# A change to a kernel

A Trainium2 kernel in raw Bass. Each change is traced through the code before it is run; then its result is given, and at the end why.

## The inputs

From the reference program:

~~~python
kernel_name = 'mk_adj_ffn_d1_adj_r2_86e5a4'
~~~

The reference program's inputs, by name, type and shape:

~~~text
x: float32 [512, 128]
adj: int32 [512, 512]
L0_gnn_h_neigh: float32 [512, 128]
L0_gnn_Wq: float32 [128, 128]
L0_gnn_bq: float32 [128]
L0_gnn_Wk: float32 [128, 128]
L0_gnn_bk: float32 [128]
L0_gnn_Wv: float32 [128, 128]
L0_gnn_bv: float32 [128]
L0_gnn_Wo: float32 [128, 128]
L0_gnn_bo: float32 [128]
L0_gnn_E: float32 [2, 128]
L0_ffn_Wr: float32 [128, 8]
L0_ffn_br: float32 [8]
L0_ffn_ln_g: float32 [8, 128]
L0_ffn_ln_b: float32 [8, 128]
L0_ffn_W1: float32 [8, 128, 512]
L0_ffn_b1: float32 [8, 512]
L0_ffn_W2: float32 [8, 512, 128]
L0_ffn_b2: float32 [8, 128]
~~~

## The kernel

This version passes the check below. Parts that the changes do not touch are left out, as marked.

~~~python
from contextlib import ExitStack
import concourse.bass as bass
from concourse import mybir
ALU = mybir.AluOpType
ACT = mybir.ActivationFunctionType
F32 = mybir.dt.float32
F32R = mybir.dt.float32r
BF16 = mybir.dt.bfloat16
I32 = mybir.dt.int32
U32 = mybir.dt.uint32
P = 128
EPS = 1e-5
MASKED = -1e9
LOWEST_MAX = -1e8
TINY = 1e-30
HEAD_ROWS = 32
PARTS = 2
def gnn_ffn_kernel(nc, x, adj, h_neigh, Wq, bq, Wk, bk, Wv, bv, Wo, bo, E, Wr, br, ln_g, ln_b, W1, b1, W2, b2, out):
    T, D = x.shape
    N = h_neigh.shape[0]
    NE, _, F = W1.shape
    NT, NI, FC = T // P, N // P, F // P
    DH = 16
    H = D // DH
    G = 4
    NG = H // G
    HT = 2
    NHALF = NT // HT
    TOK = HT * P
    NU = NHALF * NG
# ... lines 31 to 37 stand in the diff
    LEAD = NS_U + 6
    NP_RING = 2 * G
    NXE_RING = 3
    NH_RING = 8
    HALF_E = NE * FC
    C_E1, C_BK, C_BQ, NEARLY = 0, 1, 2, 3
    C_B1, C_G, C_B = NEARLY, NEARLY + NE * FC, NEARLY + NE * FC + NE
    NROWS = NE * FC + 2 * NE
    with ExitStack() as ctx:
        def sb(name, shape, dt):
            return ctx.enter_context(nc.sbuf_tensor(name, shape, dt))
        def sem(name):
            return ctx.enter_context(nc.semaphore(name))
        bank = [ctx.enter_context(nc.psum_tensor(f"bank{i}", [P, 512], F32)) for i in range(8)]
        S_BANK, X_BANK, O_BANK, MISC = [0, 1], [2, 3, 4], [5, 6], 7
        x_sb = sb("x_sb", [P, NT, D], F32)
# ... lines 54 to 56 left out
        wo_sb = sb("wo_sb", [P, D], F32)
        row_e1 = sb("row_e1", [1, D], F32)
        rows_qk = sb("rows_qk", [2, D], F32)
        rows = sb("rows", [NROWS, D], F32)
# ... lines 61 to 67 left out
        ident = sb("ident", [P, P], F32)
        identb = sb("identb", [P, P], BF16)
        pick_q = sb("pick_q", [P, PARTS, H, MAXROW], F32R)
        pick_k = sb("pick_k", [P, PARTS, H, MAXROW], F32R)
        warm = sb("warm", [P, 512], BF16)
        scrap = sb("scrap", [P, 1], F32)
        half_pow = sb("half_pow", [P, NT], F32)
        euler = sb("euler", [P, HT], F32)
        expert_no = sb("expert_no", [P, NE], F32)
# ... lines 77 to 80 left out
        xn1 = sb("xn1", [P, NT, D], F32)
        xb = sb("xb", [P, NT, D], F32)
        xn1T = sb("xn1T", [P, T], F32)
# ... lines 84 to 90 stand in the diff
        KA = sb("KA", [KROWS, H, N], F32R)
        Va = sb("Va", [P, NI, H, HEAD_ROWS], F32)
        maskb = sb("maskb", [P, NT, N], BF16)
        maskT = sb("maskT", [P, NI, T], BF16)
# ... lines 95 to 102 stand in the diff
        rden = sb("rden", [P, NU, HT * G], F32)
        o_nat = sb("o_nat", [P, NHALF, HT, H, DH], F32)
        o_natT = sb("o_natT", [P, NHALF, TOK], F32)
        x2 = sb("x2", [P, NT, D], F32)
        stats2 = sb("stats2", [P, NT, 6], F32)
        mv2 = sb("mv2", [P, NT, 2], F32)
        vw = sb("vw", [P, NT, 2], F32)
        rvw = sb("rvw", [P, NT, 2], F32)
        sw = sb("sw", [P, NT], F32)
        sdb = sb("sdb", [P, NT], F32)
        xn2 = sb("xn2", [P, NT, D], F32)
        xn2T = sb("xn2T", [P, NHALF, TOK], F32)
        logits = sb("logits", [P, NT, NE], F32)
# ... lines 116 to 122 left out
        wfirst = sb("wfirst", [P, NT, NE], F32)
        wsecond = sb("wsecond", [P, NT, NE], F32)
        wexp = sb("wexp", [P, NT, NE], F32)
# ... lines 126 to 132 stand in the diff
        in_hn, in_wo, in_rows, in_bc, in_adj = (sem(n) for n in ("in_hn", "in_wo", "in_rows", "in_bc", "in_adj"))
        in_x = [sem(f"in_x_{half}") for half in range(NHALF)]
        in_e1, in_bias_rows, in_wk, in_wq, in_wv = (sem(n) for n in ("in_e1", "in_bias_rows", "in_wk", "in_wq", "in_wv"))
        e1_ready, cols_early_ready, early_done = sem("e1_ready"), sem("cols_early_ready"), sem("early_done")
        wq_done, wk_done, wv_done, wqT_ready, wkT_ready, wvT_ready, khi_ready = (
            sem(n) for n in ("wq_done", "wk_done", "wv_done", "wqT_ready", "wkT_ready", "wvT_ready", "khi_ready"))
        va_const_ready, expert_no_ready, warm_ready, half_pow_ready = (
            sem(n) for n in ("va_const_ready", "expert_no_ready", "warm_ready", "half_pow_ready"))
        in_adj2, in_bc2 = sem("in_adj2"), sem("in_bc2")
        in_small, in_w1, in_w2 = sem("in_small"), [sem(f"in_w1_{e}") for e in range(NE)], [sem(f"in_w2_{e}") for e in range(NE)]
        ident_ready, pick_zero, pick_ready, const_ready, pool_step = sem("ident_ready"), sem("pick_zero"), sem("pick_ready"), sem("const_ready"), sem("pool_step")
        dve_step, act_step = sem("dve_step"), sem("act_step")
# ... lines 145 to 152 stand in the diff
        picked, heads_ready = sem("picked"), sem("heads_ready")
        s_done, s_used = sem("s_done"), sem("s_used")
        nmax_ready, nmaxT_done, nmaxT_ready, nmax_in = sem("nmax_ready"), sem("nmaxT_done"), sem("nmaxT_ready"), sem("nmax_in")
        st_done, exp_done, pv_done, o_ready = sem("st_done"), sem("exp_done"), sem("pv_done"), sem("o_ready")
        oT_done, onat_ready, onatT_done, onatT_ready, proj_done, x2_ready = (
            sem(n) for n in ("oT_done", "onat_ready", "onatT_done", "onatT_ready", "proj_done", "x2_ready"))
        vw_ready, rvw_ready, xn2_ready, xn2T_done, xn2T_ready = (
            sem(n) for n in ("vw_ready", "rvw_ready", "xn2_ready", "xn2T_done", "xn2T_ready"))
        logits_done, gap_ready, egap_ready, wexp_ready, wexpT_done, wexpT_ready, b2_done, acc0_ready, logits_used = (
            sem(n) for n in ("logits_done", "gap_ready", "egap_ready", "wexp_ready", "wexpT_done", "wexpT_ready", "b2_done", "acc0_ready", "logits_used"))
        oT_used = sem("oT_used")
# ... lines 164 to 171 stand in the diff
        def tile_of(r):
            return r // 2 % HT, 2 * (r // (2 * HT)) + r % 2
        @block.sync
        def _(sp):
            sp.dma_start(x_sb[:, 0:HT, :], x[0:TOK, :].rearrange("(t p) d -> p t d", p=P)).then_inc(in_x[0], 16)
            sp.dma_start(w_sb[:, 1, :], Wk).then_inc(in_wk, 16)
            sp.dma_start(rows_qk[0:1, :], bk.rearrange("(a d) -> a d", a=1)).then_inc(in_bias_rows, 16)
            sp.dma_start(rows_qk[1:2, :], bq.rearrange("(a d) -> a d", a=1)).then_inc(in_bias_rows, 16)
            sp.dma_start(adj_sb[:, 0:HT, :], adj[0:TOK, :].rearrange("(t p) n -> p t n", p=P)).then_inc(in_adj, 16)
            sp.dma_start(w_sb[:, 2, :], Wv).then_inc(in_wv, 16)
            sp.dma_start(adj_sb[:, HT:NT, :], adj[TOK:T, :].rearrange("(t p) n -> p t n", p=P)).then_inc(in_adj2, 16)
            sp.dma_start(bv_bc[:], bv.partition_broadcast(P)).then_inc(in_bc, 16)
            sp.dma_start(wo_sb[:], Wo).then_inc(in_wo, 16)
            sp.dma_start(rows[0:NE * FC, :], b1.rearrange("e (c p) -> (e c) p", p=P)).then_inc(in_rows, 16)
            sp.dma_start(rows[NE * FC:NE * FC + NE, :], ln_g).then_inc(in_rows, 16)
# ... lines 187 to 197 stand in the diff
                sp.wait_ge(y_used, NE * (half + 1))
                sp.dma_start(out[half * TOK:(half + 1) * TOK, :].rearrange("(t p) d -> p t d", p=P),
                             acc[:, (NE - 1) % 2, half * HT:(half + 1) * HT, :]).then_inc(stored, 16)
            sp.wait_ge(stored, 16 * NHALF)
        @block.gpsimd
        def _(pool):
            steps = [0]
            def step(ins):
                steps[0] += 1
                ins.then_inc(pool_step, 1)
                pool.wait_ge(pool_step, steps[0])
            pool.dma_start(row_e1[:], E[1:2, :]).then_inc(in_e1, 16)
            step(pool.memset(ident[:], 0.0))
            pool.affine_select(out=ident[:], in_=ident[:], compare_op=ALU.not_equal, fill=1.0, base=0,
                               pattern=[[-1, P]], channel_multiplier=1).then_inc(ident_ready, 1)
            pool.memset(half_pow[:], -0.5)
# ... lines 214 to 217 left out
            def first_rstd(half):
                pool.wait_ge(const_ready, rest[0])
                pool.wait_ge(var1_ready, half + 1)
                pool.tensor_tensor(rstd[:, half * HT:(half + 1) * HT], var_eps[:, half * HT:(half + 1) * HT],
                                   half_pow[:, 0:HT], ALU.pow).then_inc(rstd1_ready, 1)
# ... lines 223 to 235 left out
            pool.memset(Va[:, :, :, DH:DH + 1], 1.0).then_inc(va_const_ready, 1)
# ... lines 237 to 240 left out
            for t in range(HT, NT):
                pool.tensor_scalar(maskb[:, t, :], adj_sb[:, t, :], 0.0, MASKED, ALU.is_equal, ALU.mult).then_inc(maskb2_ready, 1)
            pool.iota(expert_no[:], pattern=[[1, NE]], base=0, channel_multiplier=0,
# ... lines 244 to 249 left out
            for t in range(NT):
                last = pool.tensor_tensor(xb[:, t, :], x_sb[:, t, :], bo_bc[:], ALU.add)
            last.then_inc(xb_ready, 1)
            def w1_rest(e):
                pool.wait_ge(w1hi_ready, e + 1)
                pool.tensor_tensor(w1_part[:, e, 1, :], w1_sb[:, e, :], w1_part[:, e, 0, :].bitcast(F32),
                                   ALU.subtract).then_inc(w1part_ready, 1)
            for e in range(NE // 2):
                w1_rest(e)
# ... lines 259 to 266 stand in the diff
                    for e in range(NE // 2, NE):
# ... lines 268 to 274 stand in the diff
            pe.wait_ge(warm_ready, 1)
            keep_warm(WARM0)
            pe.wait_ge(ident_ready, 1)
            pe.wait_ge(in_hn, 16)
            for i in range(NI):
                last = pe.transpose(bank[2][:, i * P:(i + 1) * P], hn_sb[:, i, :], ident[:])
            last.then_inc(hT_done, 1)
            pe.wait_ge(in_e1, 16)
            pe.transpose(bank[MISC][:, C_E1:C_E1 + 1], row_e1[:], ident[0:1, 0:1]).then_inc(early_done, 1)
            pe.wait_ge(in_wk, 16)
            pe.transpose(bank[1][:, P:2 * P], w_sb[:, 1, :], ident[:]).then_inc(wk_done, 1)
            pe.wait_ge(in_wq, 16)
            pe.transpose(bank[6][:, 0:P], w_sb[:, 0, :], ident[:]).then_inc(wq_done, 1)
            def transpose_xn1(half):
                pe.wait_ge(xn1_ready, half + 1)
                if half == 1:
                    pe.wait_ge(msgT_ready, 1)
# ... lines 292 to 294 left out
            def project_q(half):
                pe.wait_ge(xn1T_ready, half + 1)
                pe.wait_ge(wqT_ready, 1)
                b = bank[(3, 6)[half]][:, half * TOK:(half + 1) * TOK]
                pe.matmul(b, wT[:, 0, :], xn1T[:, half * TOK:(half + 1) * TOK], start=True, stop=True).then_inc(q_done, 1)
            def transpose_wv():
                pe.wait_ge(in_wv, 16)
                pe.wait_ge(wqT_ready, 1)
                pe.transpose(bank[6][:, 0:P], w_sb[:, 2, :], ident[:]).then_inc(wv_done, 1)
            def project_v():
                pe.wait_ge(wvT_ready, 1)
                for i in range(NI):
                    last = pe.matmul(bank[5][:, i * P:(i + 1) * P], msgT[:, i * P:(i + 1) * P], wT[:, 2, :], start=True, stop=True)
                last.then_inc(v_done, 1)
# ... lines 309 to 311 left out
            pe.transpose(bank[MISC][:, C_BK:C_BQ + 1], rows_qk[:], ident[0:2, 0:2]).then_inc(early_done, 1)
            pe.wait_ge(wkT_ready, 1)
            pe.wait_ge(msgT_ready, 1)
            pe.matmul(bank[4][:], wT[:, 1, :], msgT[:], start=True, stop=True).then_inc(k_done, 1)
# ... lines 316 to 323 stand in the diff
                at = slice(0, N) if what == 0 else slice(half * TOK, (half + 1) * TOK)
# ... lines 325 to 341 stand in the diff
                t, j = tile_of(r)
                t += half * HT
                if n == NS_U:
                    pe.wait_ge(const_ready, 4)
                if n == NG * NS_U:
                    pe.wait_ge(const_ready, 5)
# ... lines 348 to 366 stand in the diff
            def transposed_scores(n):
                u, r = n // NX_U, n % NX_U
# ... lines 369 to 375 stand in the diff
                    pe.wait_ge(maskT_ready, half + 1)
                if n >= len(X_BANK):
                    pe.wait_ge(exp_done, n - len(X_BANK) + 1)
                b = bank[X_BANK[n % len(X_BANK)]]
                pe.matmul(b[:], identb[:], maskT[:, 2 * ip:2 * ip + 2, half * TOK:(half + 1) * TOK], start=True, stop=False)
                for k in range(2):
                    i = 2 * ip + k
                    last = pe.matmul(b[:, k * TOK:(k + 1) * TOK], KA[:, head, i * P:(i + 1) * P],
                                     QA[:, head, half * TOK:(half + 1) * TOK], start=False, stop=(k == 1))
                last.then_inc(st_done, 1)
            def weighted_values(q):
                u, ip = q // NIP, q % NIP
                half, g = unit[u]
# ... lines 389 to 392 left out
                pe.wait_ge(exp_done, G * (q + 1))
# ... lines 394 to 400 left out
            def transpose_output(u):
                pe.wait_ge(o_ready, u + 1)
                misc_free()
                for t in range(HT):
                    last = pe.transpose(bank[MISC][:, t * P:(t + 1) * P], O_sb[:, u, t * P:(t + 1) * P], ident[:])
                last.then_inc(oT_done, 1)
                misc_uses.append((onat_ready, u + 1))
            def transpose_normalised(half):
                misc_free()
                for t in range(HT):
                    last = pe.transpose(bank[MISC][:, t * P:(t + 1) * P],
                                        o_nat[:, half, t, :, :].rearrange("p h d -> p (h d)"), ident[:])
                last.then_inc(onatT_done, 1)
                misc_uses.append((onatT_ready, half + 1))
            def project(half):
                misc_free()
                for t in range(HT):
                    last = pe.matmul(bank[MISC][:, t * P:(t + 1) * P], o_natT[:, half, t * P:(t + 1) * P], wT[:, 3, :],
                                     start=True, stop=True)
                last.then_inc(proj_done, 1)
                misc_uses.append((x2_ready, half + 1))
            def transpose_xn2(half):
                pe.wait_ge(xn2_ready, half + 1)
                misc_free()
                for t in range(HT):
                    last = pe.transpose(bank[MISC][:, t * P:(t + 1) * P], xn2[:, half * HT + t, :], ident[:])
                last.then_inc(xn2T_done, 1)
                misc_uses.append((xn2T_ready, half + 1))
            def route(half):
                pe.wait_ge(in_small, 32)
                misc_free()
                for t in range(HT):
                    last = pe.matmul(bank[MISC][:, t * NE:(t + 1) * NE], xn2T[:, half, t * P:(t + 1) * P], wr_sb[:],
                                     start=True, stop=True)
                last.then_inc(logits_done, 1)
                misc_uses.append((logits_used, half + 1))
            def transpose_weights(half):
                pe.wait_ge(wexp_ready, half + 1)
                misc_free()
                for t in range(HT):
                    last = pe.transpose(bank[MISC][0:NE, t * P:(t + 1) * P], wexp[:, half * HT + t, :], ident[:])
                last.then_inc(wexpT_done, 1)
                misc_uses.append((wexpT_ready, half + 1))
            def output_bias(half):
                misc_free()
                for t in range(HT):
                    last = pe.matmul(bank[MISC][:, t * P:(t + 1) * P], wexpT[:, half, t * P:(t + 1) * P], b2_sb[:],
                                     start=True, stop=True)
                last.then_inc(b2_done, 1)
                misc_uses.append((acc0_ready, half + 1))
            def hidden(n):
# ... lines 452 to 455 left out
                if n < len(X_BANK):
                    pe.wait_ge(exp_done, NU * NX_U - len(X_BANK) + n + 1)
# ... lines 458 to 464 left out
            def expert_out(n):
                e, c, m = n % HALF_E // FC, n % FC, n // FC
                if n < FC:
                    pe.wait_ge(s_used, NU * NS_U)
# ... lines 469 to 478 left out
            def transpose_masks(half):
                pe.wait_ge(ident_ready, 2)
                if half == 0:
                    pe.wait_ge(maskb_ready, HT)
                else:
                    pe.wait_ge(maskb2_ready, HT)
                misc_free()
                b = bank[MISC][:].bitcast(BF16)
                for i in range(NI):
                    for k in range(HT):
                        last = pe.transpose(b[:, i * TOK + k * P:i * TOK + (k + 1) * P],
                                            maskb[:, half * HT + k, i * P:(i + 1) * P], identb[:])
                last.then_inc(mT_done, 1)
# ... lines 492 to 545 stand in the diff
                if n >= FC:
                    expert_out(n - FC)
                if n in tail:
                    tail[n]()
        @block.scalar
        def _(act):
# ... lines 552 to 554 left out
            act.dma_start(x_sb[:, HT:NT, :], x[TOK:T, :].rearrange("(t p) d -> p t d", p=P)).then_inc(in_x[1], 16)
            act.wait_ge(warm_ready, 1)
            act.activation(scrap[:], warm[:, 0:1], ACT.Exp)
            act.wait_ge(early_done, 1)
            act.activation(cols[:, C_E1:C_E1 + 1], bank[MISC][:, C_E1:C_E1 + 1], ACT.Copy).then_inc(e1_ready, 1)
            act.wait_ge(e1_ready, 1)
# ... lines 561 to 598 stand in the diff
                    act.wait_ge(pv_done, n // G - 1)
                act.activation(PT[:, n % NP_RING, :], bank[X_BANK[n % len(X_BANK)]][:], ACT.Exp).then_inc(exp_done, 1)
            def output(u):
                act.wait_ge(pv_done, NIP * (u + 1))
                act.activation(O_sb[:, u, :], bank[O_BANK[u % 2]][:, 0:TOK], ACT.Copy).then_inc(o_ready, 1)
            def w1_rounded(e):
                act.wait_ge(in_w1[e], 16)
                act.activation(w1_part[:, e, 0, :], w1_sb[:, e, :], ACT.Copy).then_inc(w1hi_ready, 1)
            def from_misc(done, dst, ready, half, rows_=P):
                act.wait_ge(done, half + 1)
                act.activation(dst, bank[MISC][0:rows_, 0:TOK], ACT.Copy).then_inc(ready, 1)
# ... lines 610 to 629 stand in the diff
                act.activation(hid[:, n % NH_RING, :], bank[X_BANK[(NU * NX_U + n) % len(X_BANK)]][:, 0:TOK], ACT.Gelu,
# ... lines 631 to 643 stand in the diff
            steps = [0]
            def step(ins):
                steps[0] += 1
                ins.then_inc(dve_step, 1)
                dve.wait_ge(dve_step, steps[0])
            def first_norm(half):
                ts = range(half * HT, (half + 1) * HT)
                dve.wait_ge(in_x[half], 16)
                for t in ts:
                    last = dve.bn_stats(stats[:, t, :], x_sb[:, t, :])
                step(last)
                for t in ts:
                    last = dve.bn_aggr(mv[:, t, :], stats[:, t, :])
                step(last)
                dve.tensor_scalar(var_eps[:, half * HT:(half + 1) * HT], mv[:, half * HT:(half + 1) * HT, 1], EPS, None,
                                  ALU.add).then_inc(var1_ready, 1)
            def first_norm_b(half):
                dve.wait_ge(rstd1_ready, half + 1)
                for t in range(half * HT, (half + 1) * HT):
                    last = dve.tensor_scalar(xn1[:, t, :], x_sb[:, t, :], mv[:, t, 0:1], rstd[:, t:t + 1], ALU.subtract, ALU.mult)
                last.then_inc(xn1_ready, 1)
# ... lines 665 to 674 stand in the diff
            first_norm(0)
            dve.wait_ge(pick_zero, 2)
            dve.wait_ge(ident_ready, 1)
            head_rows = ident[:].rearrange("p (h d) -> p h d", d=DH).unsqueeze(2).broadcast_to([P, H, 2, DH])
            for part in range(PARTS):
                q_cols = pick_q[:, part, :, :].rearrange("p h (c r d) -> p h c r d", c=2, d=DH)[:, :, part, :, :]
                k_cols = pick_k[:, part, :, :].rearrange("p h (r c d) -> p h r c d", c=2, d=DH)[:, :, :, part, :]
                dve.tensor_copy(q_cols, head_rows).then_inc(pick_ready, 1)
                dve.tensor_copy(k_cols, head_rows).then_inc(pick_ready, 1)
            first_norm_b(0)
# ... lines 685 to 699 stand in the diff
            first_norm_b(1)
            def values():
# ... lines 702 to 704 left out
                for i in range(NI):
                    last = dve.tensor_tensor(Va[:, i, :, 0:DH], bank[5][:, i * P:(i + 1) * P].rearrange("p (h d) -> p h d", d=DH),
                                             bv_bc[:].rearrange("p (h d) -> p h d", d=DH), ALU.add)
                last.then_inc(va_ready, 1)
            def maximum(n):
                u, r = n // NS_U, n % NS_U
# ... lines 711 to 713 left out
                if n == NG * NS_U:
                    dve.wait_ge(maskb2_ready, HT)
                dve.wait_ge(s_done, n + 1)
# ... lines 717 to 729 stand in the diff
                o = bank[MISC][:, 0:TOK].rearrange("p (t j r) -> p t j r", t=HT, j=G)
                d = den[:, u, :].rearrange("p (t j) -> p t j", j=G)
                step(dve.tensor_scalar(d, o[:, :, :, DH], TINY, None, ALU.max))
                step(dve.reciprocal(rden[:, u, :], den[:, u, :]))
                for t in range(HT):
                    r = rden[:, u, t * G:(t + 1) * G].unsqueeze(2).broadcast_to([P, G, DH])
                    last = dve.tensor_tensor(o_nat[:, half, t, G * g:G * g + G, :], o[:, t, :, 0:DH], r, ALU.mult)
                last.then_inc(onat_ready, 1)
            def second_norms(half):
                ts = slice(half * HT, (half + 1) * HT)
                dve.wait_ge(proj_done, half + 1)
                dve.wait_ge(xb_ready, 1)
                dve.tensor_tensor(x2[:, ts, :], bank[MISC][:, 0:TOK].rearrange("p (t d) -> p t d", d=D), xb[:, ts, :],
                                  ALU.add).then_inc(x2_ready, 1)
# ... lines 744 to 746 left out
                step(last)
                for t in range(half * HT, (half + 1) * HT):
                    last = dve.bn_aggr(mv2[:, t, :], stats2[:, t, :])
                step(last)
                dve.tensor_scalar(vw[:, ts, 0], mv2[:, ts, 1], EPS, None, ALU.add)
# ... lines 752 to 762 stand in the diff
                dve.wait_ge(in_bc2, 32)
                dve.wait_ge(logits_done, half + 1)
                for t in tiles:
                    k = t - half * HT
                    last = dve.scalar_tensor_tensor(out=logits[:, t, :], in0=bank[MISC][:, k * NE:(k + 1) * NE],
                                                    scalar=sdb[:, t:t + 1], in1=br_bc[:], op0=ALU.mult, op1=ALU.add)
# ... lines 769 to 772 left out
                step(last)
                dve.tensor_tensor(gap[:, ts], top[:, ts, 1], top[:, ts, 0], ALU.subtract).then_inc(gap_ready, 1)
                for t in tiles:
                    last = dve.max_index(top_at[:, t, :], top[:, t, :], logits[:, t, :])
                step(last)
                dve.tensor_copy(top_no[:, ts, :], top_at[:, ts, 0:2])
            def router_b(half):
                ts, tiles = slice(half * HT, (half + 1) * HT), range(half * HT, (half + 1) * HT)
# ... lines 781 to 789 left out
                dve.tensor_tensor(wexp[:, ts, :], wfirst[:, ts, :], wsecond[:, ts, :], ALU.add).then_inc(wexp_ready, 1)
            def start_sum(half):
                ts = slice(half * HT, (half + 1) * HT)
                dve.wait_ge(b2_done, half + 1)
                dve.tensor_tensor(acc[:, 1, ts, :], bank[MISC][:, 0:TOK].rearrange("p (t d) -> p t d", d=D), x2[:, ts, :],
                                  ALU.add).then_inc(acc0_ready, 1)
                dve.wait_ge(acc0_ready, half + 1)
            def expert_in(m):
                half, e = m // NE, m % NE
                if e == 0:
                    dve.wait_ge(cols_ready, 1)
# ... lines 801 to 804 left out
                step(dve.tensor_scalar(xe[:, z, :], xn2T[:, half, :], cols[:, C_G + e:C_G + e + 1], cols[:, C_B + e:C_B + e + 1],
                                       ALU.mult, ALU.add))
                step(dve.tensor_copy(xe_part[:, z, 0, :], xe[:, z, :]))
                dve.tensor_tensor(xe_part[:, z, 1, :], xe[:, z, :], xe_part[:, z, 0, :].bitcast(F32), ALU.subtract).then_inc(xe_ready, 1)
            def add_expert(m):
                half, e = m // NE, m % NE
# ... lines 811 to 813 left out
                for k in range(HT):
                    t = half * HT + k
                    last = dve.scalar_tensor_tensor(out=acc[:, e % 2, t, :], in0=bank[S_BANK[m % 2]][:, k * P:(k + 1) * P],
                                                    scalar=wexp[:, t, e:e + 1], in1=acc[:, 1 - e % 2, t, :],
                                                    op0=ALU.mult, op1=ALU.add)
                last.then_inc(y_used, 1)
# ... lines 820 to 829 stand in the diff
                    normalise(0)
            normalise(1)
# ... lines 832 to 841 left out
            for m in range(NHALF * NE):
                if m + NXE_RING < NHALF * NE:
# ... lines 844 to 848 left out
                    second_norms_b(1)
                if m == 3:
# ... lines 851 to 857 stand in the diff
        'L0_ffn_b1', 'L0_ffn_W2', 'L0_ffn_b2']
_OUTS = [((512, 128), 'float32')]
def kernel(**inputs):
# ... lines 861 to 866 left out
    for name in _INS:
        a = _np.ascontiguousarray(inputs[name])
        arrays[f"in_{name}_dram"] = a
        args.append(nc.dram_tensor(f"in_{name}_dram", a.shape, _mybir.dt.from_np(a.dtype), kind="ExternalInput").ap())
    for i, (shape, dtype) in enumerate(_OUTS):
        dt = _mybir.dt.from_np(_np.dtype(dtype))
        args.append(nc.dram_tensor(f"out_{i}_dram", shape, dt, kind="ExternalOutput").ap())
# ... lines 874 to 877 left out
~~~

## The check

Each version is built for the chip and then run in the instruction-level simulator with its race detector on. The run must end, and the outputs must be finite and agree with the reference within bounds. A version can fail by a data race, a semaphore race, a deadlock, NaN or inf, wrong values, a read of memory that it has not written, or a refusal by the build. The simulator fills memory that was never written with NaN and refuses most reads of bytes that still belong to an earlier tile.

## Change 1, to the kernel above

~~~diff
--- before.py
+++ after.py
@@ -31,7 +31,7 @@
     KROWS = 96
     MAXROW = 4 * DH
     WARM0, WARM1, WARM2, WARM3, WARM4, WARM5 = 7, 3, 1, 5, 3, 3
-    assert D == P and N == 512 and T == 512 and H == 8
+    assert NE == 2 * NU and D == P and N == 512 and T == 512 and H == 8
     NS_U = HT * G
     NIP = NI // 2
     NX_U = NIP * G
@@ -84,7 +84,6 @@
         wT = sb("wT", [P, 4, D], F32)
         cols = sb("cols", [P, NEARLY + NROWS], F32)
         msgT = sb("msgT", [P, N], F32)
-        q_full = sb("q_full", [P, TOK], F32)
         q_part = sb("q_part", [P, PARTS, T], F32R)
         k_part = sb("k_part", [P, PARTS, N], F32R)
         QA = sb("QA", [KROWS, H, T], F32R)
@@ -95,8 +94,8 @@
         junk = sb("junk", [P, 2, N], BF16)
         mx = sb("mx", [P, NU, NS_U], F32)
         nmax = sb("nmax", [P, NU, NS_U], F32)
-        nmax_part = sb("nmax_part", [P, NU, HT, PARTS, G], F32R)
-        nmaxT = sb("nmaxT", [PARTS * G, NU, TOK], F32)
+        nmax_part = sb("nmax_part", [P, NU + 1, HT, PARTS * G], F32R)
+        nmaxT = sb("nmaxT", [PARTS * G, NU + 1, TOK], F32)
         PT = sb("PT", [P, NP_RING, 512], F32)
         O_sb = sb("O_sb", [P, NU, TOK], F32)
         den = sb("den", [P, NU, HT * G], F32)
@@ -126,7 +125,6 @@
         wexpT = sb("wexpT", [NE, NHALF, TOK], F32)
         w1_part = sb("w1_part", [P, NE, PARTS, F], F32R)
         xe = sb("xe", [P, NXE_RING, TOK], F32)
-        k_full = xe[:, 0:N // TOK, :].rearrange("p a n -> p (a n)")
         xe_part = sb("xe_part", [P, NXE_RING, PARTS, TOK], F32R)
         hid = PT[:, :, 0:TOK]
         acc = sb("acc", [P, 2, NT, D], F32)
@@ -145,8 +143,8 @@
         var1_ready, rstd1_ready, xn1_ready, xn1T_ready = sem("var1_ready"), sem("rstd1_ready"), sem("xn1_ready"), sem("xn1T_ready")
         xT_done, w_done, hT_done, rows_done, wo_done, q_done, k_done, v_done, mT_done = (
             sem(n) for n in ("xT_done", "w_done", "hT_done", "rows_done", "wo_done", "q_done", "k_done", "v_done", "mT_done"))
-        wT_ready, cols_ready, msgT_ready, kfull_ready, qpart_ready, kpart_ready = (
-            sem(n) for n in ("wT_ready", "cols_ready", "msgT_ready", "kfull_ready", "qpart_ready", "kpart_ready"))
+        wT_ready, cols_ready, msgT_ready, qpart_ready, kpart_ready = (
+            sem(n) for n in ("wT_ready", "cols_ready", "msgT_ready", "qpart_ready", "kpart_ready"))
         va_ready, maskb_ready, maskT_ready, woT_ready, xb_ready = (
             sem(n) for n in ("va_ready", "maskb_ready", "maskT_ready", "woT_ready", "xb_ready"))
         maskb2_ready = sem("maskb2_ready")
@@ -164,8 +162,9 @@
         w1hi_ready, w1part_ready, xe_ready, f1_done, hid_ready, f2_done, y_used, stored = (
             sem(n) for n in ("w1hi_ready", "w1part_ready", "xe_ready", "f1_done", "hid_ready", "f2_done", "y_used", "stored"))
         block = ctx.enter_context(nc.Block())
+        maxima_of = [(0, 0, G // 2), (0, G // 2, G)] + [(u, 0, G) for u in range(1, NU)]
         unit = [(half, g) for half in range(NHALF) for g in range(NG)]
-        picks = [(what, pair) for pair in range(H // 2) for what in (1, 0)]
+        picks = [(what, pair) for pair in range(H // 2) for what in (0, 1)]
         picks += [(2, pair) for pair in range(H // 2)]
         PICK_BANK = [(4, 6, 3)[n % 3] for n in range(H)] + [6] * (H // 2)
         pick_at = {0: H, 2: H + 1, 5: H + 2, 7: H + 3}
@@ -187,11 +186,12 @@
             sp.dma_start(rows[NE * FC + NE:NROWS, :], ln_b).then_inc(in_rows, 16)
             for e in range(NE):
                 sp.dma_start(w1_sb[:, e, :], W1[e]).then_inc(in_w1[e], 16)
-            for u, (half, g) in enumerate(unit):
-                sp.wait_ge(nmaxT_ready, u + 1)
-                sp.dma_start(QA[MAXROW:MAXROW + PARTS, G * g:G * g + G, half * TOK:(half + 1) * TOK].bitcast(F32),
-                             nmaxT[:, u, :]).then_inc(nmax_in, 16)
-                if u < NE // 2:
+            for m, (u, a, b) in enumerate(maxima_of):
+                half, g = unit[u]
+                sp.wait_ge(nmaxT_ready, m + 1)
+                sp.dma_start(QA[MAXROW:MAXROW + PARTS, G * g + a:G * g + b, half * TOK:(half + 1) * TOK].bitcast(F32),
+                             nmaxT[0:PARTS * (b - a), m, :]).then_inc(nmax_in, 16)
+                if b == G:
                     for e in (2 * u, 2 * u + 1):
                         sp.dma_start(w2_sb[:, e, :, :], W2[e].rearrange("(c p) d -> p c d", p=P)).then_inc(in_w2[e], 16)
             for half in range(NHALF):
@@ -259,8 +259,8 @@
             for half in range(NHALF):
                 ts = slice(half * HT, (half + 1) * HT)
                 pool.wait_ge(vw_ready, half + 1)
-                pool.tensor_tensor(rvw[:, ts, :].rearrange("p t k -> p (t k)"), vw[:, ts, :].rearrange("p t k -> p (t k)"),
-                                   half_pow[:], ALU.pow).then_inc(rvw_ready, 1)
+                for k in (1, 0):
+                    pool.tensor_tensor(rvw[:, ts, k], vw[:, ts, k], half_pow[:, 0:HT], ALU.pow).then_inc(rvw_ready, 1)
                 pool.wait_ge(gap_ready, half + 1)
                 pool.tensor_tensor(egap[:, ts], euler[:], gap[:, ts], ALU.pow).then_inc(egap_ready, 1)
                 if half == 0:
@@ -268,7 +268,7 @@
                         w1_rest(e)
         @block.tensor
         def _(pe):
-            misc_uses = [(cols_early_ready, 1)]
+            misc_uses = [(cols_early_ready, 2)]
             def keep_warm(times):
                 for _ in range(times):
                     pe.matmul(bank[2][:], warm[:, 0:P], warm[:], start=True, stop=True)
@@ -316,8 +316,6 @@
             project_q(0)
             transpose_wv()
             keep_warm(WARM1)
-            project_v()
-            keep_warm(WARM2)
             def pick(n):
                 what, pair = picks[n]
                 half = max(what - 1, 0)
@@ -325,17 +323,21 @@
                 src, pick_w = (k_part, pick_k) if what == 0 else (q_part, pick_q)
                 if what == 0:
                     pe.wait_ge(kpart_ready, 1)
-                else:
+                if what or n == PICK_BANK.index(3):
                     pe.wait_ge(qpart_ready, half + 1)
                 pe.wait_ge(pick_ready, 2 * PARTS)
+                if n == PICK_BANK.index(6):
+                    pe.wait_ge(wvT_ready, 1)
                 former = [m for m in range(n) if PICK_BANK[m] == PICK_BANK[n]]
                 if former:
-                    pe.wait_ge(heads_ready, 2 * (former[-1] + 1))
+                    pe.wait_ge(heads_ready, evacuated(former[-1], 1))
                 b = bank[PICK_BANK[n]]
                 for part in range(PARTS):
                     last = pe.matmul(b[:, at], pick_w[:, part, 2 * pair:2 * pair + 2, :].rearrange("p a r -> p (a r)"),
                                      src[:, part, at], start=(part == 0), stop=(part == PARTS - 1))
                 last.then_inc(picked, 1)
+            def evacuated(n, a):
+                return 2 * (n - n % 2) + 2 * a + n % 2 + 1 if n < H else 2 * n + a + 1
             def score(n):
                 u, r = n // NS_U, n % NS_U
                 half, g = unit[u]
@@ -348,19 +350,20 @@
                 if t % HT == 0:
                     pair = (G * g + j) // 2
                     last_pick = max(picks.index((1 + half, pair)), picks.index((0, pair)))
-                    pe.wait_ge(heads_ready, 2 * last_pick + 1 + j % 2)
+                    pe.wait_ge(heads_ready, evacuated(last_pick, j % 2))
                 if n >= 2:
                     pe.wait_ge(s_used, n - 1)
                 pe.matmul(bank[S_BANK[n % 2]][:], QA[:, G * g + j, t * P:(t + 1) * P], KA[:, G * g + j, :],
                           start=True, stop=True).then_inc(s_done, 1)
-            def transpose_maxima(u):
-                pe.wait_ge(nmax_ready, u + 1)
-                misc_free()
-                for t in range(HT):
-                    last = pe.transpose(bank[MISC][0:PARTS * G, t * P:(t + 1) * P],
-                                        nmax_part[:, u, t, :, :].bitcast(F32).rearrange("p a b -> p (a b)"), ident[:])
+            def transpose_maxima(m):
+                rows_m = PARTS * (maxima_of[m][2] - maxima_of[m][1])
+                pe.wait_ge(nmax_ready, m + 1)
+                misc_free()
+                for t in range(HT):
+                    last = pe.transpose(bank[MISC][0:rows_m, t * P:(t + 1) * P],
+                                        nmax_part[:, m, t, 0:rows_m].bitcast(F32), ident[:])
                 last.then_inc(nmaxT_done, 1)
-                misc_uses.append((nmaxT_ready, u + 1))
+                misc_uses.append((nmaxT_ready, m + 1))
             def misc_free():
                 if misc_uses:
                     pe.wait_ge(*misc_uses[-1])
@@ -369,7 +372,9 @@
                 half, g = unit[u]
                 ip, head = r // G, G * g + r % G
                 if r == 0:
-                    pe.wait_ge(nmax_in, 16 * (u + 1))
+                    pe.wait_ge(nmax_in, 16 * (u + 1 + (u > 0)))
+                if n == G // 2:
+                    pe.wait_ge(nmax_in, 16 * 2)
                 if n == 0:
                     pe.wait_ge(heads_ready, 2 * H)
                 if n % (NG * NX_U) == 0:
@@ -492,54 +497,53 @@
                 misc_uses.append((maskT_ready, half + 1))
             pick(0)
             pick(1)
+            project_v()
             keep_warm(WARM3)
             pe.wait_ge(const_ready, 2)
             for n in range(NS_U):
                 score(n)
                 if n < H - 2:
                     pick(n + 2)
-                if n == 3:
+                if n == 4:
                     transpose_xn1(1)
-                if n == NS_U - 1:
-                    transpose_masks(0)
+                if n == 6:
+                    transpose_maxima(0)
+            transpose_masks(0)
             for n in range(NS_U, NS_U + 2):
                 score(n)
             pe.wait_ge(heads_ready, 2 * H)
             project_q(1)
             keep_warm(WARM4)
-            transpose_maxima(0)
-            pe.wait_ge(in_rows, 16 * 3)
-            pe.wait_ge(in_wo, 16)
-            keep_warm(2)
-            misc_free()
-            pe.transpose(bank[MISC][:, 0:NROWS], rows[:], ident[0:NROWS, 0:NROWS])
-            pe.transpose(bank[MISC][:, P:2 * P], wo_sb[:], ident[:]).then_inc(rows_done, 1)
-            misc_uses.append((woT_ready, 1))
+            transpose_maxima(1)
             score(NS_U + 2)
-            keep_warm(WARM5)
-            score(NS_U + 3)
-            keep_warm(WARM5)
-            scored = NS_U + 4
-            late = {5: lambda: transpose_masks(1), 13: lambda: transpose_output(0), 21: lambda: transpose_output(1),
-                    23: lambda: transpose_normalised(0), 25: lambda: project(0), 27: lambda: transpose_output(2),
-                    29: lambda: transpose_xn2(0), 31: lambda: route(0)}
+            scored = NS_U + 3
+            def transpose_rows():
+                pe.wait_ge(in_rows, 16 * 3)
+                pe.wait_ge(in_wo, 16)
+                misc_free()
+                pe.transpose(bank[MISC][:, 0:NROWS], rows[:], ident[0:NROWS, 0:NROWS])
+                pe.transpose(bank[MISC][:, P:2 * P], wo_sb[:], ident[:]).then_inc(rows_done, 1)
+                misc_uses.append((woT_ready, 1))
+            late = {7: transpose_rows, 5: lambda: transpose_masks(1), 13: lambda: transpose_output(0), 20: lambda: transpose_output(1),
+                    22: lambda: transpose_normalised(0), 24: lambda: project(0), 26: lambda: transpose_output(2),
+                    28: lambda: transpose_xn2(0), 30: lambda: route(0)}
             for n in range(NU * NX_U):
                 transposed_scores(n)
                 if n in pick_at:
                     pick(pick_at[n])
-                while scored < min(n + 1 + LEAD, 2 * n + 2 + NS_U + 4, NU * NS_U):
+                while scored < min(n + 1 + LEAD, 2 * n + 2 + NS_U + 3, NU * NS_U):
                     score(scored)
                     scored += 1
                 if n % NX_U == 3 and n // NX_U + 1 < NU:
-                    transpose_maxima(n // NX_U + 1)
+                    transpose_maxima(n // NX_U + 2)
                 if n % G == 1 and n >= G + 1:
                     weighted_values(n // G - 1)
                 if n in late:
                     late[n]()
             tail = {1: lambda: weighted_values(NU * NIP - 1), 3: lambda: transpose_output(3),
-                    6: lambda: transpose_weights(0), 8: lambda: output_bias(0),
-                    10: lambda: transpose_normalised(1), 12: lambda: project(1), 17: lambda: transpose_xn2(1),
-                    19: lambda: route(1), 25: lambda: transpose_weights(1), 27: lambda: output_bias(1)}
+                    8: lambda: transpose_weights(0), 10: lambda: output_bias(0),
+                    12: lambda: transpose_normalised(1), 14: lambda: project(1), 20: lambda: transpose_xn2(1),
+                    22: lambda: route(1), 27: lambda: transpose_weights(1), 29: lambda: output_bias(1)}
             for n in range(NHALF * HALF_E + FC):
                 if n < NHALF * HALF_E:
                     hidden(n)
@@ -561,38 +565,38 @@
             act.wait_ge(hT_done, 1)
             act.activation(msgT[:], bank[2][:], ACT.Identity, bias=cols[:, C_E1:C_E1 + 1]).then_inc(msgT_ready, 1)
             act.wait_ge(early_done, 2)
-            act.activation(cols[:, C_BK:C_BQ + 1], bank[MISC][:, C_BK:C_BQ + 1], ACT.Copy).then_inc(cols_early_ready, 1)
-            act.wait_ge(cols_early_ready, 1)
+            act.activation(cols[:, C_BK:C_BK + 1], bank[MISC][:, C_BK:C_BK + 1], ACT.Copy).then_inc(cols_early_ready, 1)
+            act.activation(cols[:, C_BQ:C_BQ + 1], bank[MISC][:, C_BQ:C_BQ + 1], ACT.Copy, scale=float(DH) ** -0.5).then_inc(cols_early_ready, 1)
+            act.wait_ge(cols_early_ready, 2)
             act.wait_ge(k_done, 1)
             act.activation(k_part[:, 0, :], bank[4][:], ACT.Identity, bias=cols[:, C_BK:C_BK + 1]).then_inc(khi_ready, 1)
-            act.activation(k_full[:], bank[4][:], ACT.Identity, bias=cols[:, C_BK:C_BK + 1]).then_inc(kfull_ready, 1)
             act.wait_ge(wv_done, 1)
             act.activation(wT[:, 2, :], bank[6][:, 0:P], ACT.Copy).then_inc(wvT_ready, 1)
-            def heads(n):
+            def head(n, a):
                 what, pair = picks[n]
                 at = slice(0, N) if what == 0 else slice((what - 1) * TOK, what * TOK)
                 act.wait_ge(picked, n + 1)
-                for a in range(2):
-                    act.activation((QA if what else KA)[0:MAXROW, 2 * pair + a, at],
-                                   bank[PICK_BANK[n]][64 * a:64 * (a + 1), at], ACT.Copy).then_inc(heads_ready, 1)
+                act.activation((QA if what else KA)[0:MAXROW, 2 * pair + a, at],
+                               bank[PICK_BANK[n]][64 * a:64 * (a + 1), at], ACT.Copy).then_inc(heads_ready, 1)
             def masks(half):
                 act.wait_ge(mT_done, half + 1)
                 act.activation(maskT[:, :, half * TOK:(half + 1) * TOK], bank[MISC][:].bitcast(BF16).rearrange("p (i t) -> p i t", i=NI),
                                ACT.Copy).then_inc(maskT_ready, 1)
-            def maxima(u):
-                act.wait_ge(nmaxT_done, u + 1)
-                act.activation(nmaxT[:, u, :], bank[MISC][0:PARTS * G, 0:TOK], ACT.Copy).then_inc(nmaxT_ready, 1)
-            for n in range(H):
-                heads(n)
-                if n == 5:
+            def maxima(m):
+                rows_m = PARTS * (maxima_of[m][2] - maxima_of[m][1])
+                act.wait_ge(nmaxT_done, m + 1)
+                act.activation(nmaxT[0:rows_m, m, :], bank[MISC][0:rows_m, 0:TOK], ACT.Copy).then_inc(nmaxT_ready, 1)
+            for pair in range(H // 2):
+                for a in range(2):
+                    head(2 * pair, a)
+                    head(2 * pair + 1, a)
+                if pair == 3:
+                    maxima(0)
+                if pair == 2:
                     act.wait_ge(xT_done, 2)
                     act.activation(xn1T[:, TOK:T], bank[2][:, 0:TOK], ACT.Copy).then_inc(xn1T_ready, 1)
             masks(0)
-            maxima(0)
-            act.wait_ge(rows_done, 1)
-            act.activation(cols[:, NEARLY:NEARLY + NROWS], bank[MISC][:, 0:NROWS], ACT.Copy).then_inc(cols_ready, 1)
-            act.activation(wT[:, 3, :], bank[MISC][:, P:2 * P], ACT.Copy).then_inc(woT_ready, 1)
-            act.wait_ge(cols_ready, 1)
+            maxima(1)
             def exponential(n):
                 act.wait_ge(st_done, n + 1)
                 if n >= NP_RING:
@@ -610,20 +614,27 @@
             for n in range(NU * NX_U):
                 exponential(n)
                 if n in pick_at:
-                    heads(pick_at[n])
+                    head(pick_at[n], 0)
+                    head(pick_at[n], 1)
                 if n == 5:
                     masks(1)
+                if n == 7:
+                    act.wait_ge(rows_done, 1)
+                    act.activation(cols[:, NEARLY:NEARLY + NROWS], bank[MISC][:, 0:NROWS], ACT.Copy).then_inc(cols_ready, 1)
+                    act.activation(wT[:, 3, :], bank[MISC][:, P:2 * P], ACT.Copy).then_inc(woT_ready, 1)
                 if n % NX_U == 3 and n // NX_U + 1 < NU:
-                    maxima(n // NX_U + 1)
+                    maxima(n // NX_U + 2)
                 if n % NX_U == 1 and n > NX_U:
                     output(n // NX_U - 1)
                 if n % 2 == 0 and 2 <= n < 2 + 2 * NE:
                     w1_rounded(n // 2 - 1)
-                if n == 23:
+                if n == 22:
                     from_misc(onatT_done, o_natT[:, 0, :], onatT_ready, 0)
-                if n == 29:
+                if n == 28:
                     from_misc(xn2T_done, xn2T[:, 0, :], xn2T_ready, 0)
             for n in range(NHALF * HALF_E):
+                if n == 0:
+                    act.wait_ge(cols_ready, 1)
                 act.wait_ge(f1_done, n + 1)
                 if n >= NH_RING:
                     act.wait_ge(f2_done, n - NH_RING + 1)
@@ -631,13 +642,13 @@
                                bias=cols[:, C_B1 + n % HALF_E:C_B1 + n % HALF_E + 1]).then_inc(hid_ready, 1)
                 if n == 1:
                     output(NU - 1)
-                if n == 6:
+                if n == 8:
                     from_misc(wexpT_done, wexpT[:, 0, :], wexpT_ready, 0, NE)
-                if n == 10:
+                if n == 12:
                     from_misc(onatT_done, o_natT[:, 1, :], onatT_ready, 1)
-                if n == 17:
+                if n == 20:
                     from_misc(xn2T_done, xn2T[:, 1, :], xn2T_ready, 1)
-                if n == 25:
+                if n == 27:
                     from_misc(wexpT_done, wexpT[:, 1, :], wexpT_ready, 1, NE)
         @block.vector
         def _(dve):
@@ -665,10 +676,11 @@
             def queries(half):
                 at = slice(half * TOK, (half + 1) * TOK)
                 dve.wait_ge(q_done, half + 1)
-                step(dve.tensor_scalar(q_full[:], bank[(3, 6)[half]][:, at], cols[:, C_BQ:C_BQ + 1], float(DH) ** -0.5,
-                                       ALU.add, ALU.mult))
-                step(dve.tensor_copy(q_part[:, 0, at], q_full[:]))
-                dve.tensor_tensor(q_part[:, 1, at], q_full[:], q_part[:, 0, at].bitcast(F32), ALU.subtract).then_inc(qpart_ready, 1)
+                step(dve.tensor_scalar(q_part[:, 0, at], bank[(3, 6)[half]][:, at], cols[:, C_BQ:C_BQ + 1], None, ALU.add))
+            def query_rests(half):
+                at = slice(half * TOK, (half + 1) * TOK)
+                dve.scalar_tensor_tensor(out=q_part[:, 1, at], in0=bank[(3, 6)[half]][:, at], scalar=cols[:, C_BQ:C_BQ + 1],
+                                         in1=q_part[:, 0, at].bitcast(F32), op0=ALU.add, op1=ALU.subtract).then_inc(qpart_ready, 1)
             dve.memset(warm[:], 0.0).then_inc(warm_ready, 1)
             dve.memset(pick_q[:].bitcast(F32), 0.0).then_inc(pick_zero, 1)
             dve.memset(pick_k[:].bitcast(F32), 0.0).then_inc(pick_zero, 1)
@@ -685,15 +697,16 @@
             dve.wait_ge(wk_done, 1)
             dve.tensor_copy(wT[:, 1, :], bank[1][:, P:2 * P]).then_inc(wkT_ready, 1)
             dve.wait_ge(wq_done, 1)
-            dve.tensor_copy(wT[:, 0, :], bank[6][:, 0:P]).then_inc(wqT_ready, 1)
+            dve.tensor_scalar(wT[:, 0, :], bank[6][:, 0:P], float(DH) ** -0.5, None, ALU.mult).then_inc(wqT_ready, 1)
             dve.wait_ge(xT_done, 1)
             dve.tensor_copy(xn1T[:, 0:TOK], bank[0][:, 0:TOK]).then_inc(xn1T_ready, 1)
             first_norm(1)
-            dve.wait_ge(cols_early_ready, 1)
+            dve.wait_ge(cols_early_ready, 2)
             queries(0)
             dve.wait_ge(khi_ready, 1)
-            dve.wait_ge(kfull_ready, 1)
-            dve.tensor_tensor(k_part[:, 1, :], k_full[:], k_part[:, 0, :].bitcast(F32), ALU.subtract).then_inc(kpart_ready, 1)
+            dve.scalar_tensor_tensor(out=k_part[:, 1, :], in0=bank[4][:], scalar=cols[:, C_BK:C_BK + 1],
+                                     in1=k_part[:, 0, :].bitcast(F32), op0=ALU.add, op1=ALU.subtract).then_inc(kpart_ready, 1)
+            query_rests(0)
             dve.wait_ge(in_adj, 16)
             for t in range(HT):
                 dve.tensor_scalar(maskb[:, t, :], adj_sb[:, t, :], 0.0, MASKED, ALU.is_equal, ALU.mult).then_inc(maskb_ready, 1)
@@ -717,13 +730,14 @@
                 dve.tensor_tensor_reduce(out=junk[:, n % 2, :], in0=bank[S_BANK[n % 2]][:],
                                          in1=maskb[:, unit[u][0] * HT + t, :], scale=1.0, scalar=-3e38,
                                          op0=ALU.add, op1=ALU.max, accum_out=mx[:, u, t * G + j:t * G + j + 1]).then_inc(s_used, 1)
-            def negative_maxima(u):
-                dve.wait_ge(s_used, NS_U * (u + 1))
-                nm = nmax[:, u, :].rearrange("p (t j) -> p t j", j=G)
-                step(dve.tensor_scalar(nmax[:, u, :], mx[:, u, :], LOWEST_MAX, -1.0, ALU.max, ALU.mult))
-                step(dve.tensor_copy(nmax_part[:, u, :, 0, :], nm))
-                dve.tensor_tensor(nmax_part[:, u, :, 1, :], nm, nmax_part[:, u, :, 0, :].bitcast(F32),
-                                  ALU.subtract).then_inc(nmax_ready, 1)
+            def negative_maxima(m):
+                u, a, b = maxima_of[m]
+                dve.wait_ge(s_used, NS_U * u + HT * b)
+                nm = nmax[:, u, :].rearrange("p (t j) -> p t j", j=G)[:, :, a:b]
+                parts = [nmax_part[:, m, :, part * (b - a):(part + 1) * (b - a)] for part in range(PARTS)]
+                step(dve.tensor_scalar(nm, mx[:, u, :].rearrange("p (t j) -> p t j", j=G)[:, :, a:b], LOWEST_MAX, -1.0, ALU.max, ALU.mult))
+                step(dve.tensor_copy(parts[0], nm))
+                dve.tensor_tensor(parts[1], nm, parts[0].bitcast(F32), ALU.subtract).then_inc(nmax_ready, 1)
             def normalise(u):
                 half, g = unit[u]
                 dve.wait_ge(oT_done, u + 1)
@@ -752,11 +766,12 @@
                 dve.tensor_scalar(vw[:, ts, 1], mv2[:, ts, 1], 1.0 + EPS, EPS * EPS, ALU.mult, ALU.add).then_inc(vw_ready, 1)
             def second_norms_b(half):
                 ts = slice(half * HT, (half + 1) * HT)
-                dve.wait_ge(rvw_ready, half + 1)
+                dve.wait_ge(rvw_ready, 2 * half + 1)
                 for t in range(half * HT, (half + 1) * HT):
                     last = dve.tensor_scalar(xn2[:, t, :], x2[:, t, :], mv2[:, t, 0:1], rvw[:, t, 1:2], ALU.subtract, ALU.mult)
                 last.then_inc(xn2_ready, 1)
                 step(dve.tensor_tensor(sw[:, ts], vw[:, ts, 1], rvw[:, ts, 1], ALU.mult))
+                dve.wait_ge(rvw_ready, 2 * half + 2)
                 step(dve.tensor_tensor(sdb[:, ts], sw[:, ts], rvw[:, ts, 0], ALU.mult))
             def router(half):
                 ts, tiles = slice(half * HT, (half + 1) * HT), range(half * HT, (half + 1) * HT)
@@ -820,10 +835,13 @@
                 dve.wait_ge(y_used, m + 1)
             for n in range(NU * NS_U):
                 maximum(n)
+                if n == NS_U // 2 - 1:
+                    negative_maxima(0)
                 if n % NS_U == NS_U - 1:
-                    negative_maxima(n // NS_U)
+                    negative_maxima(n // NS_U + 1)
                 if n == NS_U + 1:
                     queries(1)
+                    query_rests(1)
                 if n == NS_U + 3:
                     values()
                 if n == LEAD + 13:
@@ -851,7 +869,7 @@
                     router(1)
                 if m == 4:
                     router_b(1)
-                if m == 5:
+                if m == 6:
                     start_sum(1)
 _INS = ['x', 'adj', 'L0_gnn_h_neigh', 'L0_gnn_Wq', 'L0_gnn_bq', 'L0_gnn_Wk', 'L0_gnn_bk', 'L0_gnn_Wv', 'L0_gnn_bv',
         'L0_gnn_Wo', 'L0_gnn_bo', 'L0_gnn_E', 'L0_ffn_Wr', 'L0_ffn_br', 'L0_ffn_ln_g', 'L0_ffn_ln_b', 'L0_ffn_W1',
~~~

### Trace

1. The hunks in order.
- The assert adds NE == 2*NU.
- `q_full` goes. `nmax_part` and `nmaxT` gain a slot (NU + 1).
- The `k_full` alias and `kfull_ready` go.
- `maxima_of` is added, and `picks` swaps to keys first.
- The SP loop sends five maxima DMAs on `nmax_in`.
- Pool splits the `rvw` power in two.
- PE: `misc_uses` starts at 2, `project_v` moves, `pick` has new waits, `evacuated` is added, `transpose_maxima(m)` is indexed by m, the `nmax_in` thresholds change, `transpose_rows` goes late, and the late and tail tables shift.
- ACT: bias columns are copied separately, `head(n, a)` replaces `heads`, and the late copies move.
- DVE: the query scale is folded into Wq, the remainders are computed from PSUM, and `negative_maxima(m)` changes.
- The norm waits change, and `start_sum(1)` moves to m == 6.

2. Constants. H = 8, G = 4, NG = 2, NHALF = 2, so NU = 4, NE = 8, NS_U = 8, NI = 4, NIP = 2, NX_U = 8. `maxima_of` = (0,0,2), (0,2,4), (1,0,4), (2,0,4), (3,0,4). W2 loads occur for b == 4, that is u = 0..3, giving e = 0..7, each once.

3. Does `evacuated` match ACT's order? ACT issues head(0,0), head(1,0), head(0,1), head(1,1), giving counts 1, 2, 3, 4. The formula `2 * (n - n % 2) + 2 * a + n % 2 + 1` gives 1, 3 for n=0 and 2, 4 for n=1. For n=4, a=1 it gives 11, and for n=7, a=1 it gives 16. For n=8 it gives 17 and 18, matching `head(pick_at[n], 0)` and `head(pick_at[n], 1)`. All agree.

4. Are the pick banks free? They run 4,6,3,4,6,3,4,6, then 6.
- pick(0) overwrites the key projection in bank 4. `kpart_ready` follows DVE's PSUM read, and that read waited on `khi_ready`, so ACT's read is finished too.
- pick(1) in bank 6 waits `wvT_ready`.
- pick(2) is the first in bank 3. `n == PICK_BANK.index(3)` adds `qpart_ready` 1, which comes after `query_rests(0)` reads bank 3.
- pick(7) waits 11, which needs pick 5, issued after score(3).
- pick(8) waits 16, plus `qpart_ready` 2.

No hole appears here.

5. Can the first score loop block?
- score(0) needs heads 2 and score(1) needs 4, and picks 0 and 1 are already issued. score(4) needs evacuated(3,0) = 6 and score(5) needs 8, with picks 2 and 3 issued after scores 0 and 1.
- At n == 4 `transpose_xn1(1)` is issued, and ACT reaches `xT_done` 2 after pair 2, whose picks 4 and 5 are issued by then.
- At n == 6 `transpose_maxima(0)` needs `nmax_ready` 1. DVE gives it after maximum(3), with `s_used` at 0 + 2*2 = 4.
- ACT's maxima(0) follows pair 3, with pick(7) issued after score(5). `transpose_masks(0)` waits `nmaxT_ready` 1, and ACT then runs masks(0) and maxima(1) in PE's order.

No cycle is found.

6. Were the removed buffers guarding anything? `queries` writes `q_part` part 0 with a completed `step`, then `query_rests` reads it and PSUM. Each `scalar_tensor_tensor` has one PSUM tensor input, one SBUF tensor and a pointer scalar, which is within the Trainium skill's PSUM page limit of one PSUM tensor input. Scaling both `wT[:, 0, :]` and the BQ column by DH^-0.5 gives the former (q + b)*scale. `cols_early_ready` 2 covers both bias columns.

7. Do the new `nmax_part` layout and DMA agree? For m=0, part 0 fills columns 0:2 and part 1 fills 2:4. Transposed rows 0..3 go to QA rows 64 and 65, heads 0 and 1, in the same order. For m=1 the DMA targets heads 2 and 3. `nmaxT[0:rows_m]` is written for exactly those rows. Values are right once the DMA has landed.

8. Does a wait on `nmax_in` identify its DMA? SP runs `sp.wait_ge(nmaxT_ready, m + 1)`, then a DMA with `.then_inc(nmax_in, 16)`. The PE reader for u = 0 is `pe.wait_ge(nmax_in, 16 * (u + 1 + (u > 0)))`, which is 16, and `if n == G // 2` asks for 32 at n = 2.

PE program order is transpose_maxima(0), the masks, two scores, `project_q(1)`, `transpose_maxima(1)`, score(10), and only then transposed_scores(0) with its wait for 16. ACT's maxima(1) raises `nmaxT_ready` to 2 without consulting `nmax_in`. SP can therefore issue DMA m=1 while DMA m=0 is still in flight. No printed line on SP, ACT, DVE or PE waits for `nmax_in` >= 16 before that second issue.

9. Does queue order rescue it? The Trainium skill's DMA page says that a DMA's semaphore gathers increments from up to 16 independent engines, that completion is not FIFO per issuing engine, and that two DMAs in flight on one semaphore let a lower threshold pass early. Here 16 could be composed partly of DMA 1's increments while some of DMA 0's bytes are missing. transposed_scores(0) then reads `QA` rows 64 and 65 of head 0 without a guarantee.

10. Was this gated before? The old `transpose_maxima(1)` sat at n = 3 of the transposed-score loop, behind transposed_scores(0)'s wait for 16. DMA 1 could not start before DMA 0 was seen complete. The new code keeps that shape for m=2: it is transposed at n = 3, after the wait for 32 at n = 2. m=3 (n = 11) follows the wait for 48 at n = 8, and m=4 (n = 19) follows the wait for 64. Only the split first unit has overlapping increments below a used threshold.

11. The remaining places.
- `rvw_ready` is raised by Pool for k=1, then k=0. Thresholds 1, 2 and 3, 4 fit, and the order is one engine's.
- `transpose_rows` at n = 7 follows masks(1) at 5 on both PE and ACT. `woT_ready` is raised after the cols copy, so the next misc use is guarded.
- transpose_output(1) at 20 follows output(1) at 17, and transpose_output(2) at 26 follows output(2) at 25. The ACT copies at 22 and 28 match PE, as do the tail copies at 8, 12, 20 and 27.
- `project_v` in bank 5 precedes `values()` at n = 11. `keep_warm(WARM4)` on bank 2 follows `xn1T_ready` 2.

12. Weighing. Banks, counts, layouts and issue order hold in the printed lines. The fault is the wait for 16 on `nmax_in` with two unordered DMAs feeding it. It exists by construction on every schedule as an ambiguous wait, even where the data happens to arrive in time. The race detector is expected to report it as a semaphore race at the first transposed score's wait, or when the second DMA is issued.

Verdict before the run: it fails with a semaphore race (chance of passing: 8 in 100).

### Result

The version failed with a semaphore race.

~~~text
SemaphoreRace: SP (I-75) increments semaphore 183:nmax_in from 16 to 32 and is not ordered after PE (I-318)'s wait for it >= 16, which can be met by SP (I-73) (incremented it to 16) and also by this update: on hardware the wait may pass after either.
~~~

## Trying a fix

Steps 8 to 10 of the trace already found this. SP (I-73) and SP (I-75) are the DMAs for m = 0 and m = 1, and PE (I-318) is transposed_scores(0)'s wait for 16 on semaphore 183. DMA 0 needs a semaphore of its own; making SP wait would also work, but would serialise the two transfers.

~~~diff
--- before.py
+++ after.py
@@ -160,4 +160,5 @@
             sem(n) for n in ("logits_done", "gap_ready", "egap_ready", "wexp_ready", "wexpT_done", "wexpT_ready", "b2_done", "acc0_ready", "logits_used"))
         oT_used = sem("oT_used")
+        nmax_first = sem("nmax_first")
         w1hi_ready, w1part_ready, xe_ready, f1_done, hid_ready, f2_done, y_used, stored = (
             sem(n) for n in ("w1hi_ready", "w1part_ready", "xe_ready", "f1_done", "hid_ready", "f2_done", "y_used", "stored"))
@@ -191,5 +192,5 @@
                 sp.wait_ge(nmaxT_ready, m + 1)
                 sp.dma_start(QA[MAXROW:MAXROW + PARTS, G * g + a:G * g + b, half * TOK:(half + 1) * TOK].bitcast(F32),
-                             nmaxT[0:PARTS * (b - a), m, :]).then_inc(nmax_in, 16)
+                             nmaxT[0:PARTS * (b - a), m, :]).then_inc(nmax_in if m else nmax_first, 16)
                 if b == G:
                     for e in (2 * u, 2 * u + 1):
@@ -373,7 +374,7 @@
                 ip, head = r // G, G * g + r % G
                 if r == 0:
-                    pe.wait_ge(nmax_in, 16 * (u + 1 + (u > 0)))
+                    pe.wait_ge(nmax_in if u else nmax_first, 16 * (u + 1))
                 if n == G // 2:
-                    pe.wait_ge(nmax_in, 16 * 2)
+                    pe.wait_ge(nmax_in, 16)
                 if n == 0:
                     pe.wait_ge(heads_ready, 2 * H)
~~~

Only DMA 0 raises nmax_first, so its 16 is unambiguous. On nmax_in, DMA 1 gives 16, awaited at n = 2, and DMA 2, whose maxima are transposed at n = 3, gives 32, awaited at n = 8. DMAs 3 and 4 give 48 and 64, each issued after the preceding wait. The added semaphore replaces the removed kfull_ready in the count. The remaining risk is a fault behind this one, since the report names only one pair. Chance of passing: 88 in 100.

The patched version passed the check.

The patched version passed in the simulator; it was not run on a chip. Each wait on `nmax_first` and `nmax_in` now counts only DMAs that no later DMA can stand in for, so the fault is cured and the check is not merely quieted. No ordering is added and nothing is given up: DMA 1 may still overlap DMA 0. The pass confirms the version as a whole; no hunk of change 1 was tested alone.

## Why change 1 failed

The rule comes from the message and from the Trainium skill's DMA page: a DMA's engines finish independently, and two DMAs in flight on one semaphore can fill a count before the first has landed. Before the change, PE's wait for 16 stood ahead of `transpose_maxima(1)`. By that page a chip could be harmed: the matmuls at n = 0 and n = 1 could read `QA` rows 64 and 65 too early. Not run.

The trace in hindsight. The forecast before the first run was right, and it named the kind of failure. Steps 8, 9 and 10 decide the case and hold: the second DMA's release, the completion rule and the old protection. Recounted, the later entries of step 10 also hold: 32 at n = 2, 48 at n = 8 and 64 at n = 16 each come before the next transpose of maxima. The result settles which wait and which update collide. The patched version leaves the picks, scaling and late-copy order of steps 3 to 7 and 11 as they were, and passes with them.

To carry over. When a change splits one DMA into two on a shared semaphore, or moves the producer of the second ahead of the wait on the first, check that the second is ordered after that wait, or after the first DMA's completion. If it is ordered after neither, reaching the lower threshold does not prove that the first DMA has landed, and a wait that is to prove the first alone needs separate semaphores or an added order.
